# Reordering of the query and key columns of the QKV weight and bias moved from the host into the setup splits on ScalarE and VectorE

A Trainium2 kernel in raw Bass, reviewed for correctness before it was run.

## The reference

~~~python
import numpy as np
import jax
import jax.numpy as jnp
def _softmax(x, axis=-1):
    return jax.nn.softmax(x, axis=axis)
def _gelu(x):
    return jax.nn.gelu(x, approximate=True)
def _silu(x):
    return jax.nn.silu(x)
def _sigmoid(x):
    return jax.nn.sigmoid(x)
def _layernorm(x, axis=-1, eps=1e-05):
    m = jnp.mean(x, axis=axis, keepdims=True)
    v = jnp.var(x, axis=axis, keepdims=True)
    return (x - m) / jnp.sqrt(v + eps)
def _scatter_add(tgt, idx, src, axis=0):
    return tgt.at[idx].add(src)
def _segment_sum(src, seg, n):
    return jax.ops.segment_sum(src, seg, n)
kernel_name = 'mk_sandwich_d1_jaxref_r8_2447eb'
def setup_inputs(seed: int=0):
    np.random.seed(seed)
    _w = jnp.asarray
    def _L0_attn_setup():
        import jax, jax.numpy as jnp
        import numpy as np
        EMBED_DIM = 256
        N_HEADS = 16
        HEAD_DIM = EMBED_DIM // N_HEADS
        B, T = (2, 256)
        def rope(x, pos):
            half = HEAD_DIM // 2
            freqs = 10000.0 ** (-jnp.arange(half, dtype=jnp.float32) / half)
            theta = pos[:, None].astype(jnp.float32) * freqs[None, :]
            sin = jnp.sin(theta)[None, None, :, :]
            cos = jnp.cos(theta)[None, None, :, :]
            x1 = x[..., 0::2]
            x2 = x[..., 1::2]
            return jnp.concatenate([x1 * cos - x2 * sin, x1 * sin + x2 * cos], axis=-1)
        key = jax.random.key(seed)
        k1, k2, k3, k4, k5 = jax.random.split(key, 5)
        bound_qkv = 1.0 / np.sqrt(EMBED_DIM)
        return {'x': jax.random.normal(k1, (B, T, EMBED_DIM), dtype=jnp.float32), 'w_qkv': jax.random.uniform(k2, (3 * EMBED_DIM, EMBED_DIM), minval=-bound_qkv, maxval=bound_qkv), 'b_qkv': jax.random.uniform(k3, (3 * EMBED_DIM,), minval=-bound_qkv, maxval=bound_qkv), 'w_out': jax.random.uniform(k4, (EMBED_DIM, EMBED_DIM), minval=-bound_qkv, maxval=bound_qkv), 'b_out': jax.random.uniform(k5, (EMBED_DIM,), minval=-bound_qkv, maxval=bound_qkv)}
    _L0_attn_in = _L0_attn_setup()
    def _L0_ffn_setup():
        import jax, jax.numpy as jnp
        import numpy as np
        B, S, D, H = (4, 256, 256, 1024)
        def fwht(x):
            orig_shape = x.shape
            n = orig_shape[-1]
            x = x.reshape(-1, n)
            h = 1
            while h < n:
                xb = x.reshape(-1, n // (2 * h), 2, h)
                a = xb[:, :, 0, :]
                b = xb[:, :, 1, :]
                x = jnp.stack([a + b, a - b], axis=2).reshape(-1, n)
                h *= 2
            scale = jnp.asarray(1.0 / np.sqrt(n), dtype=x.dtype)
            return (x * scale).reshape(orig_shape)
        key = jax.random.key(seed)
        kx, k1, k2, k3 = jax.random.split(key, 4)
        x = jax.random.normal(kx, (B, S, D), dtype=jnp.float32)
        W1 = jax.random.normal(k1, (H, D), dtype=jnp.float32) * (1.0 / np.sqrt(D))
        W2 = jax.random.normal(k2, (D, H), dtype=jnp.float32) * (1.0 / np.sqrt(H))
        W3 = jax.random.normal(k3, (H, D), dtype=jnp.float32) * (1.0 / np.sqrt(D))
        return {'x': x, 'W1': W1, 'W2': W2, 'W3': W3}
    _L0_ffn_in = _L0_ffn_setup()
    _d = {'L0_attn_x': _L0_attn_in['x'], 'L0_attn_w_qkv': _L0_attn_in['w_qkv'], 'L0_attn_b_qkv': _L0_attn_in['b_qkv'], 'L0_attn_w_out': _L0_attn_in['w_out'], 'L0_attn_b_out': _L0_attn_in['b_out'], 'L0_ffn_W1': _L0_ffn_in['W1'], 'L0_ffn_W2': _L0_ffn_in['W2'], 'L0_ffn_W3': _L0_ffn_in['W3']}
    _x0 = _d['L0_attn_x']
    _d['L0_attn_x'] = jax.random.normal(jax.random.fold_in(jax.random.key(seed), 1), (4, 512, 256), dtype=_x0.dtype)
    del _x0
    return _d
def reference(L0_attn_x, L0_attn_w_qkv, L0_attn_b_qkv, L0_attn_w_out, L0_attn_b_out, L0_ffn_W1, L0_ffn_W2, L0_ffn_W3):
    def _L0_attn_ref(x, w_qkv, b_qkv, w_out, b_out):
        import jax, jax.numpy as jnp
        import numpy as np
        EMBED_DIM = 256
        N_HEADS = 16
        HEAD_DIM = EMBED_DIM // N_HEADS
        B, T = (2, 256)
        def rope(x, pos):
            half = HEAD_DIM // 2
            freqs = 10000.0 ** (-jnp.arange(half, dtype=jnp.float32) / half)
            theta = pos[:, None].astype(jnp.float32) * freqs[None, :]
            sin = jnp.sin(theta)[None, None, :, :]
            cos = jnp.cos(theta)[None, None, :, :]
            x1 = x[..., 0::2]
            x2 = x[..., 1::2]
            return jnp.concatenate([x1 * cos - x2 * sin, x1 * sin + x2 * cos], axis=-1)
        Bn, Tn, D = x.shape
        qkv = x @ w_qkv.T + b_qkv
        q, k, v = jnp.split(qkv, 3, axis=-1)
        def reshape(t):
            return t.reshape(Bn, Tn, N_HEADS, HEAD_DIM).transpose(0, 2, 1, 3)
        q, k, v = map(reshape, (q, k, v))
        pos = jnp.arange(Tn)
        q = rope(q, pos)
        k = rope(k, pos)
        scale = HEAD_DIM ** (-0.5)
        attn = jnp.einsum('bhqd,bhkd->bhqk', q, k) * scale
        causal = jnp.triu(jnp.ones((Tn, Tn), dtype=bool), k=1)
        attn = jnp.where(causal[None, None], -jnp.inf, attn)
        attn = jax.nn.softmax(attn, axis=-1)
        out = jnp.einsum('bhqk,bhkd->bhqd', attn, v)
        out = out.transpose(0, 2, 1, 3).reshape(Bn, Tn, D)
        return out @ w_out.T + b_out
    def _L0_ffn_ref(x, W1, W2, W3):
        import jax, jax.numpy as jnp
        import numpy as np
        B, S, D, H = (4, 256, 256, 1024)
        def fwht(x):
            orig_shape = x.shape
            n = orig_shape[-1]
            x = x.reshape(-1, n)
            h = 1
            while h < n:
                xb = x.reshape(-1, n // (2 * h), 2, h)
                a = xb[:, :, 0, :]
                b = xb[:, :, 1, :]
                x = jnp.stack([a + b, a - b], axis=2).reshape(-1, n)
                h *= 2
            scale = jnp.asarray(1.0 / np.sqrt(n), dtype=x.dtype)
            return (x * scale).reshape(orig_shape)
        up_gate = jnp.einsum('bsd,hd->bsh', x, W1)
        up_lin = jnp.einsum('bsd,hd->bsh', x, W3)
        hidden = jax.nn.silu(up_gate) * up_lin
        hidden = fwht(hidden)
        out = jnp.einsum('bsh,dh->bsd', hidden, W2)
        return out
    x = L0_attn_x
    x = x + _layernorm(_L0_attn_ref(_layernorm(x, axis=-1), L0_attn_w_qkv, L0_attn_b_qkv, L0_attn_w_out, L0_attn_b_out), axis=-1)
    x = x + _layernorm(_L0_ffn_ref(_layernorm(x, axis=-1), L0_ffn_W1, L0_ffn_W2, L0_ffn_W3), axis=-1)
    return x
_drawn_inputs = setup_inputs
def setup_inputs(seed=0):
    import zlib
    import numpy as np
    out = dict(_drawn_inputs(seed))
    spreads = {}
    factors = {}
    for name, (base, spread) in spreads.items():
        noise = np.random.default_rng([zlib.crc32(name.encode()), seed]).standard_normal(out[name].shape)
        drawn = base * np.exp(spread * noise) if base else spread * noise
        out[name] = jnp.asarray(drawn.astype(out[name].dtype))
    for name, factor in factors.items():
        out[name] = (out[name] * factor).astype(out[name].dtype)
    return out
~~~

## The kernel before

This version passed the check below.

Parts that the change does not touch are left out, as marked.

~~~python
from contextlib import ExitStack
import concourse.bass as bass
from concourse import mybir
F32 = mybir.dt.float32
F32R = mybir.dt.float32r
BF16 = mybir.dt.bfloat16
ALU = mybir.AluOpType
ACT = mybir.ActivationFunctionType
AX = mybir.AxisListType
BATCHES, TOKENS, DIM, HIDDEN, HEADS = 4, 512, 256, 1024, 16
HEAD = DIM // HEADS
P = 128
TILES = TOKENS // P
CH = DIM // P
HCH = HIDDEN // P
PAIRS = HEADS // 2
GROUPS = HEADS // 4
HALF = HEAD // 2
EPS = 1e-5
X_BANK = [0, 1, 2, 5]
H_BANK = [5, 3, 5, 3]
N_BANK = [5, 7, 5, 7]
Y_BANK = [6, 4]
PV_LAG = 6
SCALE = HEAD ** -0.5
W2_SCALE = HIDDEN ** -0.5
HEAD_ROWS = 3 * HEAD
QK_ROWS = 2 * HEAD_ROWS
MAX_ROWS = 2 * HEADS
KEY_COL = [0, 512, 1024, 896]
P_COLS = 1280
TAIL = 6
MAIN = HEADS - TAIL
TURNS = [(qt, 0, HEADS) for qt in range(TILES - 1)] + [(TILES - 1, 0, MAIN), (TILES - 1, MAIN, HEADS)]
N_TURNS = len(TURNS)
UNITS = []
# ... lines 37 to 39 left out
N_SCORES = len(UNITS)
# ... lines 41 to 43 left out
N_UNITS = len(UNITS) - TAIL - 1
TAIL_UNITS = range(N_UNITS, len(UNITS))
SCORE_NO = [sum(u[0] == "scores" for u in UNITS[:n]) for n in range(len(UNITS))]
TAIL_BANKS = [6 + n % 2 for n in range(TAIL)] + [7]
TAIL_AFTER = {3: (0, 2), 4: (2, 4), 5: (4, 6), 8: (6, 7)}
TAIL_COPY_AFTER = {6: 5, 8: 6}
DOWN_AFTER = 1
# ... lines 51 to 53 left out
def unit_banks(early):
    banks = [4 + n % 2 for n in range(min(early, N_UNITS))]
    order = [0, 1, 2, 3, 4, 5]
    banks += [order[n % 6] for n in range(N_UNITS - len(banks))]
    return banks[:-1] + [5] + TAIL_BANKS
MIX = """o0 o1 d0 d1 n0 n1 q0 l0 l1 e0 c0 o2 d2 y0 o3 s0 n2 y1 l2 d3 s1 n3 y2 v0 l3 q1 r0 y3 s2 s3 e1 c1 t0
    v1 e2 c2 q2 R0 r1 R1 w0 R2 R3 t1 q3 w1 r2 e3 c3 N0 N1 N2 t2 r3 N3 t3 H0 L0 H1 L1 H2 L2 H3 L3 u0 u1
    u2 u3""".split()
FIRST_MIX = "e0 c0 q0 e1 c1 q1 r0 q2 t0 r1 e2 c2 q3 t1 e3 c3 r2 t2 r3 t3".split()
MIX_LAST = """o0 o1 d0 d1 n0 n1 l0 l1 o2 d2 y0 s0 n2 o3 y1 l2 d3 s1 n3 y2 v0 l3 y3 s2 s3 v1 R0 R1 w0 R2 R3 w1 N0
    N1 N2 N3 H0 L0 H1 L1 H2 L2 H3 L3 u0 u1 u2 u3""".split()
def feed_forward_steps(units_after):
    steps, units = [], iter(range(N_UNITS if units_after else 0))
# ... lines 67 to 91 left out
    z += [("final", 0, t) for t in range(TILES)]
    return steps + rest + z, early
UNITS_AFTER = [(0, 0, 0), (3, 2, 0), (2, 3, 0), (4, 1, 0), (4, 2, 0), (4, 4, 0), (4, 4, 0), (4, 0, 0), (0, 0, 1)]
STEPS, EARLY_UNITS = feed_forward_steps(UNITS_AFTER)
STEPS_LAST, _ = feed_forward_steps(None)
UNIT_BANKS = unit_banks(EARLY_UNITS)
FIRST_UNIT_BANKS = [4 + n % 4 for n in range(N_UNITS - 1)] + [5] + TAIL_BANKS
PROBS = 10
FIRST_SELECTOR = [None, 0, 2, 9]
FIRST_TRANSFORM = [-1, -1, -1, -1, -1, 4, 8, 13]
FIRST_W2_PARTS = [14, 19]
ROOT_AFTER = 5
EARLY_SEND = (False, False)
NORMS = {"x": range(4), "y0": range(2), "y1": range(2, 4), "h0": range(2), "h1": range(2, 4),
         "z0": range(2), "z1": range(2, 4)}
LN_STEPS = {n: 2 * len(r) + 1 for n, r in NORMS.items()}
def layer_kernel(nc, x, w_qkv, b_qkv, w_out, b_out, w1, w3, w2, rope, hadamard, eye, mask, selector, out):
    ctx = ExitStack()
    with ctx:
        def sb(name, shape, dt=F32):
            return ctx.enter_context(nc.sbuf_tensor(name, shape, dt))
        def sem(name):
            return ctx.enter_context(nc.semaphore(name))
        wqkv_s = sb("wqkv_s", [P, 2, CH, 3 * DIM], F32R)
        wo_s = sb("wo_s", [P, 2, CH, DIM], F32R)
        w1_s = sb("w1_s", [P, 2, CH, HIDDEN], F32R)
        w3_s = sb("w3_s", [P, 2, CH, HIDDEN], F32R)
        w2_s = sb("w2_s", [P, 2, HCH, DIM], F32R)
        bias_s = sb("bias_s", [P, 4 * DIM], F32R)
        sixty_fourth = sb("sixty_fourth", [P, P], F32R)
        rope_t = sb("rope_t", [P, TILES, 2, 2 * HALF])
        ident = sb("ident", [P, P])
        ident_r = sb("ident_r", [P, P], F32R)
        mask_row = sb("mask_row", [P, TOKENS], BF16)
        q_t = sb("q_t", [P, 2, PAIRS, TOKENS // 2], F32R)
        k_t = sb("k_t", [P, 2, 2, PAIRS, TOKENS // 2], F32R)
        xt = q_t[:, 0, :, :].rearrange("p (s c u) t -> p s c (u t)", s=2, c=CH)
        v_t = sb("v_t", [P, TILES, HEADS, 2 * HEAD])
        def arena(name, words):
            start = nc.sbuf_base
            sb(name, [P, words])
            def place(tensor, shape, dt=F32, word=0):
# ... lines 134 to 136 left out
                assert word + words_used // (2 if dt == BF16 else 1) <= words
                return nc.alloc_sbuf_tensor_at(tensor, shape, dt, offset=start + 4 * word)
            return place
        place = arena("attend_arena", PROBS * P_COLS)
        probs = place("probs", [P, PROBS, P_COLS])
# ... lines 142 to 146 left out
        hid_s = place("hid_s", [P, 2, 2, TOKENS], F32R, word=7680)
        raw_bias = place("raw_bias", [P, 4 * DIM], word=9216)[:, :]
        bias_h = place("bias_h", [P, 4 * DIM], F32R, word=10240)[:, :]
        raw_wqkv = place("raw_wqkv", [P, CH * 3 * DIM], word=6656)[:, :]
        raw_wo = place("raw_wo", [P, CH * DIM], word=8192)[:, :]
        had = place("had", [P, P], word=11264)[:, :]
        had_s = place("had_s", [P, 2, P], F32R, word=11264 + P)
        mask_f = place("mask_f", [P, P], word=11264 + 3 * P)[:, :]
        sel = place("sel", [P, HEADS], word=11264 + 4 * P)[:, :]
        masked_scores = place("masked_scores", [P, 2, TOKENS], BF16, word=11264 + 4 * P + HEADS)
        place = arena("turned_arena", 2 * CH * TOKENS)
        xt2 = place("xt2", [P, 2, CH, TOKENS], F32R)
        raw_w1 = place("raw_w1", [P, CH * HIDDEN])[:, :]
        o_t = sb("o_t", [P, GROUPS, TOKENS])
        xa = sb("xa", [P, TILES, DIM])
        xy = sb("xy", [P, 2, TILES, DIM])
        xr, y = xy[:, 0, :, :], xy[:, 1, :, :]
        raw_w2 = o_t[:, :, :].rearrange("p a b -> p (a b)")
        raw_w3 = xy[:, :, :, :].rearrange("p a b c -> p (a b c)")
        maxima = sb("maxima", [P, 2, HEADS])
        max_s = sb("max_s", [P, 2, 2, HEADS], F32R)
        recip = sb("recip", [P, 2, HEADS])
        stats = {n: sb("stats_" + n, [P, len(r), 6]) for n, r in NORMS.items()}
        mv = {n: sb("mv_" + n, [P, len(r), 2]) for n, r in NORMS.items()}
        minus_half = sb("minus_half", [P, TILES])
        spare = sb("spare", [P, 1])
        rstd = {n: sb("rstd_" + n, [P, TILES]) for n in ("x", "y", "h", "z")}
        shift = {n: sb("shift_" + n, [P, TILES]) for n in ("x", "y", "h", "z")}
        scratch = nc.dram_tensor("qk_scratch", [2, 2, 2, 3, P, TOKENS // 2], F32, kind="Internal").ap()
        q_words, k_words = q_t[:, :, :, :].bitcast(F32), k_t[:, :, :, :, :].bitcast(F32)
        ps = ctx.enter_context(nc.psum_tensor("ps", [P, 8, 512], F32))
        names = """x_in w_qkv_in eye_in selector_in bias_in const_in w2_in w_in xr_in
            scratch_in scratch_in_late qk_in qk_in_late out_sent
            split_h split_l w2_h w2_l made_sel zeroed eyes_made half_made mask_made bias_h bias_l had_made
            transformed transformed_h transformed_l ones_made
            var_x var_y0 var_y1 var_h0 var_h1 var_z0 var_z1 ln_x ln_y0 ln_y1 ln_h0 ln_h1 ln_z0 ln_z1
            root_x root_y0 root_y1 root_h0 root_h1 root_z0 root_z1
            norm_x turned_x xt_h xt_l qk_done v_done qk_copied v_copied roped_c roped_s rotated
            turned_qk qk_h qk_l cutting scored maxed max_h max_l max_turned rows_in
            st_done exp_done masked pv_done o_copied
            turned_o recips normed turned_n on_h on_l y_done resid norm_h turned_h xt2_h xt2_l
            up_done silu_done hidden hid_h hid_l down_half down_done norm_z final""".split()
        S = {n: sem("s_" + n) for n in names}
        block = ctx.enter_context(nc.Block())
        def bank(n, cols=512):
            return ps[:, n, 0:cols]
        def triple(eng, o, lhs, rhs, first, last, skip=False):
            for n, (i, j) in enumerate(((0, 0), (0, 1), (1, 0))):
                ins = eng.matmul(o, lhs(i), rhs(j), start=first and n == 0, stop=last and n == 2,
                                 skip_group_check=skip)
            return ins
        @block.sync
        def _(sp):
            def load_x(b):
                xv = x[bass.ds(b * TOKENS, TOKENS), :].rearrange("(t p) d -> p t d", p=P)
                sp.dma_start(xa[:, :, :], xv).then_inc(S["x_in"], 16)
            def load_xr(b):
                xv = x[bass.ds(b * TOKENS, TOKENS), :].rearrange("(t p) d -> p t d", p=P)
                sp.dma_start(xr, xv).then_inc(S["xr_in"], 16)
            def pack_qk(b, early_send):
                def halves(half):
                    return slice(half * TOKENS // 2, (half + 1) * TOKENS // 2)
                def send(half):
                    done = S["scratch_in" if half == 0 else "scratch_in_late"]
                    c = halves(half)
                    rows = scratch[half].rearrange("s e j r t -> r (s e) j t")
                    def store_rows(part, blocks, term):
                        sp.dma_start(rows[:, blocks, term, :], qk_s[:, part, blocks, c].bitcast(F32)).then_inc(done, 16)
                    sp.wait_ge(S["qk_h"], b * TILES + (half + 1) * TILES // 2)
                    store_rows(0, slice(0, 2 * CH), 0)
                    store_rows(0, slice(CH, 2 * CH), 2)
                    store_rows(0, slice(0, CH), 1)
                    sp.wait_ge(S["qk_l"], b * TILES + (half + 1) * TILES // 2)
                    store_rows(1, slice(CH, 2 * CH), 1)
                    store_rows(1, slice(0, CH), 2)
                def fetch_k(half):
                    sp.wait_ge(S["scratch_in" if half == 0 else "scratch_in_late"], (b + 1) * 80)
                    for e in range(2):
                        sp.dma_start(k_words[HEAD_ROWS * e:HEAD_ROWS * e + HEAD_ROWS, half, e, :, :].rearrange("r a t -> r (a t)"),
                                     scratch[half, 1, e].rearrange("j (p a) t -> (j p) (a t)", a=PAIRS))\
                          .then_inc(S["qk_in" if half == 0 else "qk_in_late"], 16)
                def fetch_q(half):
                    sp.dma_start(q_words[0:QK_ROWS, half, :, :].rearrange("r a t -> r (a t)"),
                                 scratch[half, 0].rearrange("e j (p a) t -> (e j p) (a t)", a=PAIRS))\
                      .then_inc(S["qk_in" if half == 0 else "qk_in_late"], 16)
                send(0)
# ... lines 233 to 242 left out
            def store(b):
                for half in range(2):
                    tiles = slice(2 * half, 2 * half + 2)
                    sp.wait_ge(S["final"], b * TILES + 2 * half + 2)
                    ov = out[bass.ds(b * TOKENS + half * (TOKENS // 2), TOKENS // 2), :].rearrange("(t p) d -> p t d", p=P)
                    sp.dma_start(ov, y[:, tiles, :]).then_inc(S["out_sent"], 16)
            sp.dma_start(sel[QK_ROWS:P, :], selector).then_inc(S["selector_in"], 16)
            load_x(0)
            sp.dma_start(raw_wqkv.rearrange("p (c n) -> p c n", c=CH),
                         w_qkv.rearrange("(c p) n -> p c n", p=P)).then_inc(S["w_qkv_in"], 16)
            sp.dma_start(ident[:, :], eye).then_inc(S["eye_in"], 16)
            sp.dma_start(raw_bias[:, 0:3 * DIM], b_qkv.partition_broadcast(P)).then_inc(S["bias_in"], 16)
            sp.dma_start(raw_bias[:, 3 * DIM:], b_out.partition_broadcast(P)).then_inc(S["bias_in"], 16)
            sp.dma_start(had, hadamard).then_inc(S["const_in"], 16)
            sp.dma_start(raw_w2.rearrange("p (c n) -> p c n", c=HCH),
# ... lines 258 to 260 left out
            sp.dma_start(mask_f, mask).then_inc(S["const_in"], 16)
            for w, raw in ((w_out, raw_wo), (w1, raw_w1), (w3, raw_w3)):
                sp.dma_start(raw.rearrange("p (c n) -> p c n", c=CH), w.rearrange("(c p) n -> p c n", p=P))\
                  .then_inc(S["w_in"], 16)
            sp.wait_ge(S["zeroed"], 2)
            pack_qk(0, EARLY_SEND[0])
            load_x(1)
            sp.wait_ge(S["split_l"], 4)
            load_xr(0)
            pack_qk(1, EARLY_SEND[1])
# ... lines 271 to 282 left out
        def _(pe):
            def turn_x(b, t):
                pe.wait_ge(S["norm_x"], b * TILES + t + 1)
                for c in range(CH):
                    ins = pe.transpose(ps[:, X_BANK[t], c * P:c * P + P], xa[:, t, c * P:c * P + P], ident[:, :])
                ins.then_inc(S["turned_x"], 1)
            def qkv(b, t):
# ... lines 290 to 294 left out
                lhs = lambda c: (lambda s: xt[:, s, c, t * P:t * P + P])
                for c in range(CH):
                    triple(pe, ps[:, t % 2, :], lhs(c), lambda s: wqkv_s[:, s, c, 0:2 * DIM], c == 0, False)
                pe.matmul(ps[:, t % 2, :], sixty_fourth[:, :], bias_s[:, 0:2 * DIM], start=False, stop=True)\
                  .then_inc(S["qk_done"], 1)
                if t:
                    pe.wait_ge(S["v_copied"], b * TILES + t)
                for c in range(CH):
                    triple(pe, ps[:, 2, 0:DIM], lhs(c), lambda s: wqkv_s[:, s, c, 2 * DIM:3 * DIM], c == 0, False)
                pe.matmul(ps[:, 2, 0:DIM], sixty_fourth[:, :], bias_s[:, 2 * DIM:3 * DIM], start=False, stop=True)\
                  .then_inc(S["v_done"], 1)
            def turn_qk(b, t):
# ... lines 307 to 312 left out
            def queries(h, qt, first, stop):
                return q_t[first:stop, qt // 2, h // 2, (qt % 2) * P:(qt % 2) * P + P]
            def score_unit(b, n, banks):
                kind, qt, heads = UNITS[n]
# ... lines 317 to 425 left out
            def turn_h(b, t):
# ... lines 427 to 431 left out
                ins.then_inc(S["turned_h"], 1)
            def mix(b, order):
                for m in order:
                    t = int(m[1]) if m[1:].isdigit() else 0
# ... lines 436 to 488 left out
            for t in range(TILES):
                turn_x(0, t)
            pe.wait_ge(S["split_l"], 1)
            pe.wait_ge(S["bias_h"], 2)
            pe.wait_ge(S["bias_l"], 1)
            mix(-1, FIRST_MIX)
# ... lines 495 to 507 left out
            pe.wait_ge(S["ones_made"], 1)
            pe.wait_ge(S["split_l"], 4)
            pe.wait_ge(S["transformed_l"], 1)
            for b in range(BATCHES - 1):
# ... lines 512 to 518 left out
        def _(act):
            def high(b, t, turned, src, dst, done):
                act.wait_ge(S[turned], b * TILES + t + 1)
                act.activation(dst, src, ACT.Copy).then_inc(S[done], 1)
            def two(src):
                return src.rearrange("p (c n) -> p c n", n=P)
            def xt_high(b, t):
                high(b, t, "turned_x", two(ps[:, X_BANK[t], 0:DIM]), xt[:, 0, :, t * P:t * P + P], "xt_h")
            def qk_high(b, t):
                high(b, t, "turned_qk", two(ps[:, 7, :]), qk_s[:, 0, :, t * P:t * P + P], "qk_h")
            def copy_qkv(b, t):
                act.wait_ge(S["qk_done"], b * TILES + t + 1)
                if t >= 2:
                    act.wait_ge(S["roped_s"], b * TILES + t - 1)
                    act.wait_ge(S["roped_c"], b * TILES + t - 1)
                act.activation(qk_b[:, t % 2, :], bank(t % 2), ACT.Copy).then_inc(S["qk_copied"], 1)
                act.wait_ge(S["v_done"], b * TILES + t + 1)
                act.activation(v_t[:, t, :, 0:HEAD], ps[:, 2, 0:DIM].rearrange("p (h d) -> p h d", h=HEADS), ACT.Copy)\
                   .then_inc(S["v_copied"], 1)
            def exps(b, h):
# ... lines 539 to 548 left out
            def hid_high(b, a):
                act.wait_ge(S["hidden"], b * HCH + a + 1)
                if a >= 2:
                    act.wait_ge(S["down_done"], b * HCH + a - 1)
                act.activation(hid_s[:, a % 2, 0, :], gate[:, a % 2, :], ACT.Copy).then_inc(S["hid_h"], 1)
            def score_unit(b, n, banks):
                kind, turn, heads = UNITS[n]
                if kind == "turn":
                    qt, first, stop = TURNS[turn]
                    act.wait_ge(S["max_turned"], b * N_TURNS + turn + 1)
                    for pairs in (slice(first // 2, first // 2 + 1), slice(first // 2 + 1, stop // 2)):
                        act.activation(q_t[QK_ROWS:P, qt // 2, pairs, (qt % 2) * P:(qt % 2) * P + P],
                                       ps[0:MAX_ROWS, banks[n], 0:P].unsqueeze(1)
                                       .broadcast_to([MAX_ROWS, pairs.stop - pairs.start, P]),
                                       ACT.Copy).then_inc(S["rows_in"], 1)
                    return
                turn = turn_of(UNITS[n])
                if turn is not None:
                    qt, first, stop = TURNS[turn]
                    act.wait_ge(S["maxed"], b * N_SCORES + SCORE_NO[n] + 1)
                    if qt >= 2:
                        act.wait_ge(S["max_turned"], b * N_TURNS + (qt - 1 if first == 0 else turn))
                    act.activation(max_s[:, qt % 2, 0, first:stop], maxima[:, qt % 2, first:stop], ACT.Copy)\
                       .then_inc(S["max_h"], 1)
            def mix(b, order):
                for m in order:
                    t = int(m[1]) if m[1:].isdigit() else 0
                    if m[0] == "q":
                        copy_qkv(b + 1, t)
                    elif m[0] == "r":
                        qk_high(b + 1, t)
                    elif m[0] == "n":
                        high(b, t, "turned_n", two(ps[:, N_BANK[t], 0:DIM]), xt2[:, 0, :, t * P:t * P + P], "on_h")
                    elif m == "N0":
                        act.activation(spare[:, :], minus_half[:, 0:1], ACT.Silu)
                    elif m[0] == "H":
                        high(b, t, "turned_h", two(ps[:, H_BANK[t], 0:DIM]), xt2[:, 0, :, t * P:t * P + P], "xt2_h")
                    elif m == "u3":
                        silu(b, 0)
            def feed_forward(b, steps):
                for kind, n, i in steps:
                    if kind == "up" and i == 3:
                        silu(b, n)
                        if n == HCH - 1:
                            act.activation(spare[:, :], minus_half[:, 0:1], ACT.Exp)
                    elif kind == "gate":
                        hid_high(b, n)
                    elif kind == "unit":
                        score_unit(b + 1, n, UNIT_BANKS)
            def split(w, raw):
                act.activation(w[:, 0, :, :].rearrange("p c n -> p (c n)"), raw, ACT.Copy).then_inc(S["split_h"], 1)
            def select(n):
                rows = sel[QK_ROWS:P, :].rearrange("r (a e) -> r e a", e=2)[:, n % 2, :]
                act.activation(k_t[QK_ROWS:P, n // 2, n % 2, :, :], rows.unsqueeze(2).broadcast_to([MAX_ROWS, PAIRS, TOKENS // 2]),
                               ACT.Copy).then_inc(S["made_sel"], 1)
            act.wait_ge(S["selector_in"], 16)
            select(0)
            act.wait_ge(S["w_qkv_in"], 16)
            split(wqkv_s, raw_wqkv)
            act.wait_ge(S["bias_in"], 32)
            act.activation(bias_h, raw_bias, ACT.Copy).then_inc(S["bias_h"], 1)
            act.activation(bias_s[0:P // 2, :], raw_bias[0:P // 2, :], ACT.Copy)
            act.wait_ge(S["eye_in"], 16)
            act.activation(sixty_fourth[:, :], ident[:, :], ACT.Identity, scale=0.0, bias=2.0 / P).then_inc(S["bias_h"], 1)
            for t in range(TILES):
                xt_high(0, t)
            act.wait_ge(S["w2_in"], 16)
            act.activation(w2_s[:, 0, :, :].rearrange("p c n -> p (c n)"), raw_w2, ACT.Copy).then_inc(S["w2_h"], 1)
            mix(-1, FIRST_MIX)
            act.wait_ge(S["w_in"], 48)
            split(w1_s, raw_w1)
            split(wo_s, raw_wo)
            split(w3_s, raw_w3)
            for n in range(N_UNITS):
                score_unit(0, n, FIRST_UNIT_BANKS)
                if n in FIRST_SELECTOR:
                    select(FIRST_SELECTOR.index(n))
                if n == FIRST_W2_PARTS[0]:
                    act.wait_ge(S["transformed"], HCH)
                    act.activation(w2_s[:, 0, :, :].rearrange("p c n -> p (c n)"),
                                   ps[:, 0:4, :].rearrange("p a n -> p (a n)"), ACT.Copy, scale=W2_SCALE)\
                       .then_inc(S["transformed_h"], 1)
            def iteration(b, order, steps):
                for h in range(HEADS):
                    exps(b, h)
                    if h in TAIL_COPY_AFTER:
                        score_unit(b, TAIL_UNITS[TAIL_COPY_AFTER[h]], UNIT_BANKS if b else FIRST_UNIT_BANKS)
                if order is MIX:
                    for t in range(TILES):
                        xt_high(b + 1, t)
                mix(b, order)
                feed_forward(b, steps)
            act.sem_inc(S["norm_z"], TILES)
            for b in range(BATCHES - 1):
                iteration(b, MIX, STEPS)
            iteration(BATCHES - 1, MIX_LAST, STEPS_LAST)
        @block.gpsimd
        def _(pool):
            def root(b, which):
                tiles = slice(NORMS[which][0], NORMS[which][-1] + 1)
                r, s = rstd[which[0]][:, tiles], shift[which[0]][:, tiles]
                pool.wait_ge(S["var_" + which], (b + 1) * LN_STEPS[which])
# ... lines 651 to 658 left out
            def rope_products(b, t):
                pool.wait_ge(S["qk_copied"], b * TILES + t + 1)
                src = qk_b[:, t % 2, :].rearrange("p (s e n) -> p s e n", e=2, n=HALF * PAIRS)
                tab = rope_t[:, t, :, :].rearrange("p a (e i) -> p a e i", e=2)
                if t >= 1:
                    pool.wait_ge(S["rotated"], b * TILES + t)
                o = rot_s.rearrange("p (s e i a) -> p s e i a", e=2, i=HALF, a=PAIRS)
                for e in range(2):
                    ins = pool.tensor_tensor(o[:, :, e, :, :], src[:, :, 1 - e, :].rearrange("p s (i a) -> p s i a", a=PAIRS),
                                             tab[:, 1, e, :].unsqueeze(1).unsqueeze(3).broadcast_to([P, 4, HALF, PAIRS]), ALU.mult)
                ins.then_inc(S["roped_s"], 1)
            def hid_low(b, a):
                pool.wait_ge(S["hid_h"], b * HCH + a + 1)
                pool.tensor_tensor(hid_s[:, a % 2, 1, :], gate[:, a % 2, :], hid_s[:, a % 2, 0, :].bitcast(F32),
                                   ALU.subtract).then_inc(S["hid_l"], 1)
            def max_low(b, n):
                turn = turn_of(UNITS[n])
                if turn is not None:
                    qt, first, stop = TURNS[turn]
                    pool.wait_ge(S["max_h"], b * N_TURNS + turn + 1)
                    pool.tensor_tensor(max_s[:, qt % 2, 1, first:stop], maxima[:, qt % 2, first:stop],
                                       max_s[:, qt % 2, 0, first:stop].bitcast(F32), ALU.subtract).then_inc(S["max_l"], 1)
            def cut(b, h):
                pool.wait_ge(S["exp_done"], b * HEADS + h + 1)
# ... lines 683 to 688 left out
                pool.affine_select(out=v, in_=v, compare_op=ALU.is_ge, fill=0.0, base=0,
                                   pattern=[[1, P]], channel_multiplier=-1).then_inc(S["masked"], 1)
            def iteration(b, order, steps):
                for h in range(HEADS):
                    cut(b, h)
                    if h in TAIL_COPY_AFTER:
                        max_low(b, TAIL_UNITS[TAIL_COPY_AFTER[h]])
                    if h == ROOT_AFTER and order is MIX:
                        root(b + 1, "x")
                for m in order:
                    if m[0] == "e":
                        rope_products(b + 1, int(m[1]))
# ... lines 701 to 714 left out
            for m in FIRST_MIX:
                if m[0] == "e":
                    rope_products(0, int(m[1]))
            for n, (w, raw) in enumerate(((wo_s, raw_wo), (w3_s, raw_w3))):
                pool.wait_ge(S["split_h"], n + 3)
                pool.tensor_tensor(w[:, 1, :, :].rearrange("p c n -> p (c n)"), raw,
                                   w[:, 0, :, :].rearrange("p c n -> p (c n)").bitcast(F32), ALU.subtract)\
                    .then_inc(S["split_l"], 1)
            for n in range(N_UNITS):
                max_low(0, n)
# ... lines 725 to 728 left out
        def _(dve):
# ... lines 730 to 738 left out
            def low(b, t, ready, src, h, dst, done):
                dve.wait_ge(S[ready], b * TILES + t + 1)
                dve.tensor_tensor(dst, src, h.bitcast(F32), ALU.subtract).then_inc(S[done], 1)
            def two(src):
                return src.rearrange("p (c n) -> p c n", n=P)
            def xt_low(b, t):
                c = slice(t * P, t * P + P)
# ... lines 746 to 761 left out
            def score_unit(b, n, banks):
                kind, qt, heads = UNITS[n]
                if kind == "turn":
                    return
                dve.wait_ge(S["scored"], b * N_SCORES + SCORE_NO[n] + 1)
                if qt >= 2 and heads[0] == 0:
# ... lines 768 to 779 left out
            def norm_x(b):
                dve.wait_ge(S["ln_x"], b + 1)
                for t in range(TILES):
                    dve.tensor_scalar(xa[:, t, :], xa[:, t, :], rstd["x"][:, t:t + 1], shift["x"][:, t:t + 1],
                                      ALU.mult, ALU.subtract).then_inc(S["norm_x"], 1)
            def sums(b, t):
                if t == 0:
# ... lines 787 to 796 left out
            def projected(t):
                return ps[:, Y_BANK[t // 2], (t % 2) * DIM:(t % 2) * DIM + DIM]
            def mix(b, order):
                for m in order:
                    t = int(m[1]) if m[1:].isdigit() else 0
                    c = slice(t * P, t * P + P)
                    if m[0] == "c":
                        rope_cos(b + 1, t)
# ... lines 805 to 830 left out
                    elif m[0] == "N":
                        dve.wait_ge(S["ln_h%d" % (t // 2)], b + 1)
                        dve.tensor_scalar(y[:, t, :], xr[:, t, :], rstd["h"][:, t:t + 1], shift["h"][:, t:t + 1],
                                          ALU.mult, ALU.subtract).then_inc(S["norm_h"], 1)
                    elif m[0] == "L":
                        low(b, t, "xt2_h", two(ps[:, H_BANK[t], 0:DIM]), xt2[:, 0, :, c], xt2[:, 1, :, c], "xt2_l")
            def feed_forward(b, steps):
                for kind, n, i in steps:
# ... lines 839 to 855 left out
                                                 scalar=rstd["z"][:, i:i + 1], in1=xr[:, i, :],
                                                 op0=ALU.mult, op1=ALU.add).then_inc(S["norm_z"], 1)
                    elif kind == "final":
                        dve.wait_ge(S["norm_z"], (b + 1) * TILES + i + 1)
                        dve.tensor_scalar(y[:, i, :], y[:, i, :], shift["z"][:, i:i + 1], None, ALU.subtract)\
                           .then_inc(S["final"], 1)
            def layer_x(b):
                dve.wait_ge(S["x_in"], (b + 1) * 16)
                for t in range(TILES):
                    tile_stats("x", t, xa[:, t, :])
                variance(b, "x")
            def iteration(b, order, steps):
                if b == 0:
                    for n in TAIL_UNITS:
                        score_unit(b, n, FIRST_UNIT_BANKS)
                if order is MIX:
                    layer_x(b + 1)
                copy_o(b, 0)
                if order is MIX:
                    norm_x(b + 1)
                copy_o(b, 1)
                copy_o(b, 2)
                if order is MIX:
                    for t in range(TILES):
                        xt_low(b + 1, t)
                copy_o(b, 3)
                mix(b, order)
                feed_forward(b, steps)
            def split(w, raw, n):
                dve.wait_ge(S["split_h"], n)
                dve.tensor_tensor(w[:, 1, :, :].rearrange("p c n -> p (c n)"), raw,
                                  w[:, 0, :, :].rearrange("p c n -> p (c n)").bitcast(F32), ALU.subtract)\
                   .then_inc(S["split_l"], 1)
            dve.memset(k_t[0:QK_ROWS, 1, :, :, :].bitcast(F32), 0.0).then_inc(S["zeroed"], 1)
            dve.memset(v_t[:, :, :, HEAD:2 * HEAD], 1.0).then_inc(S["ones_made"], 1)
            layer_x(0)
            split(wqkv_s, raw_wqkv, 1)
            norm_x(0)
            dve.wait_ge(S["bias_h"], 1)
            for t in range(TILES):
                xt_low(0, t)
            dve.tensor_tensor(bias_s[P // 2:P, :], raw_bias[P // 2:P, :], bias_h[P // 2:P, :].bitcast(F32), ALU.subtract)\
               .then_inc(S["bias_l"], 1)
            dve.wait_ge(S["const_in"], 48)
            dve.tensor_copy(had_s[:, 0, :], had).then_inc(S["had_made"], 1)
            dve.tensor_scalar(had_s[:, 1, :], had, -1.0, None, ALU.mult).then_inc(S["had_made"], 1)
            dve.wait_ge(S["w2_h"], 1)
            dve.tensor_tensor(w2_s[:, 1, :, :].rearrange("p c n -> p (c n)"), raw_w2,
                              w2_s[:, 0, :, :].rearrange("p c n -> p (c n)").bitcast(F32), ALU.subtract)\
               .then_inc(S["w2_l"], 1)
            mix(-1, FIRST_MIX)
            dve.tensor_copy(ident_r[:, :], ident[:, :]).then_inc(S["eyes_made"], 1)
            dve.memset(mask_row[:, 0:TOKENS - P], 0.0).then_inc(S["mask_made"], 1)
            dve.tensor_copy(mask_row[:, TOKENS - P:], mask_f).then_inc(S["mask_made"], 1)
            dve.wait_ge(S["mask_made"], 2)
            split(w1_s, raw_w1, 2)
            for n in range(N_UNITS):
                score_unit(0, n, FIRST_UNIT_BANKS)
                if n == FIRST_W2_PARTS[1]:
                    dve.wait_ge(S["transformed_h"], 1)
                    dve.scalar_tensor_tensor(out=w2_s[:, 1, :, :].rearrange("p c n -> p (c n)"),
                                             in0=ps[:, 0:4, :].rearrange("p a n -> p (a n)"), scalar=W2_SCALE,
                                             in1=w2_s[:, 0, :, :].rearrange("p c n -> p (c n)").bitcast(F32),
                                             op0=ALU.mult, op1=ALU.subtract).then_inc(S["transformed_l"], 1)
            for b in range(BATCHES - 1):
                iteration(b, MIX, STEPS)
            iteration(BATCHES - 1, MIX_LAST, STEPS_LAST)
def kernel(**inputs):
    import numpy as np
    import concourse.bacc as bacc
    from concourse.bass_utils import run_bass_kernel_spmd
    nc = bacc.Bacc("TRN2", target_bir_lowering=False, num_devices=1)
    g = {k.split("L0_")[1]: np.asarray(v) for k, v in inputs.items()}
    order = np.arange(3 * DIM).reshape(3, PAIRS, 2, HALF, 2)
    order = np.concatenate([order[:2].transpose(0, 2, 4, 3, 1).reshape(-1), order[2].reshape(-1)])
    theta = np.arange(TOKENS, dtype=np.float32)[:, None] * (
        np.float32(10000.0) ** (-np.arange(HALF, dtype=np.float32) / np.float32(HALF)))[None, :]
    cos, sin = np.cos(theta), np.sin(theta)
    had = np.array([[1.0]], np.float32)
    while had.shape[0] < P:
        had = np.block([[had, had], [had, -had]]).astype(np.float32)
    sel = np.zeros((2, HEADS, HEADS), np.float32)
    sel[:] = -np.eye(HEADS, dtype=np.float32)
    arrays = {
        "x": g["attn_x"].reshape(BATCHES * TOKENS, DIM),
        "w_qkv": g["attn_w_qkv"][order].T,
        "b_qkv": g["attn_b_qkv"][order],
        "w_out": g["attn_w_out"].T,
        "b_out": g["attn_b_out"],
        "w1": g["ffn_W1"].T,
        "w3": g["ffn_W3"].T,
        "w2": g["ffn_W2"].T,
        "rope": np.concatenate([cos, cos, -sin, sin], axis=1).astype(np.float32),
        "hadamard": had,
        "eye": np.eye(P, dtype=np.float32),
        "mask": np.triu(np.full((P, P), -1e30, np.float32), 1),
        "selector": sel.reshape(2 * HEADS, HEADS),
    }
    arrays = {f"in_{k}": np.ascontiguousarray(v) for k, v in arrays.items()}
    args = [nc.dram_tensor(k, a.shape, mybir.dt.from_np(a.dtype), kind="ExternalInput").ap() for k, a in arrays.items()]
    out = nc.dram_tensor("out_0", (BATCHES * TOKENS, DIM), F32, kind="ExternalOutput").ap()
    layer_kernel(nc, *args, out)
    r = run_bass_kernel_spmd(nc, [arrays], core_ids=[0])
    return np.asarray(r.results[0]["out_0"]).reshape(BATCHES, TOKENS, DIM)
~~~

## The change

The host now hands over the query and key columns with whole heads together, each as its even elements followed by its odd ones. The kernel brings them into the element-major order that the rope and the packing of heads need. The setup instructions that split the weight and the bias into a rounded high part and a low remainder read their raw input through the permuted view `by_element`, so the reorder needs no pass of its own over the weights. The value columns and the output bias keep their order and are split as plain blocks.

~~~diff
--- before.py
+++ after.py
@@ -189,8 +189,10 @@
         S = {n: sem("s_" + n) for n in names}
         block = ctx.enter_context(nc.Block())
         def bank(n, cols=512):
             return ps[:, n, 0:cols]
+        def by_element(w):
+            return w.rearrange("p (a e n) -> p e n a", a=PAIRS, e=2)
         def triple(eng, o, lhs, rhs, first, last, skip=False):
             for n, (i, j) in enumerate(((0, 0), (0, 1), (1, 0))):
                 ins = eng.matmul(o, lhs(i), rhs(j), start=first and n == 0, stop=last and n == 2,
                                  skip_group_check=skip)
@@ -603,12 +605,20 @@
                                ACT.Copy).then_inc(S["made_sel"], 1)
             act.wait_ge(S["selector_in"], 16)
             select(0)
             act.wait_ge(S["w_qkv_in"], 16)
-            split(wqkv_s, raw_wqkv)
+            raw = raw_wqkv.rearrange("p (c n) -> p c n", c=CH)
+            for c in range(CH):
+                for side in range(2):
+                    n = slice(side * DIM, side * DIM + DIM)
+                    act.activation(wqkv_s[:, 0, c, n].rearrange("p (e n a) -> p e n a", e=2, a=PAIRS), by_element(raw[:, c, n]), ACT.Copy)
+            act.activation(wqkv_s[:, 0, :, 2 * DIM:], raw[:, :, 2 * DIM:], ACT.Copy).then_inc(S["split_h"], 1)
             act.wait_ge(S["bias_in"], 32)
-            act.activation(bias_h, raw_bias, ACT.Copy).then_inc(S["bias_h"], 1)
-            act.activation(bias_s[0:P // 2, :], raw_bias[0:P // 2, :], ACT.Copy)
+            for side in range(2):
+                n = slice(side * DIM, side * DIM + DIM)
+                act.activation(bias_h[:, n].rearrange("p (e n a) -> p e n a", e=2, a=PAIRS), by_element(raw_bias[:, n]), ACT.Copy)
+            act.activation(bias_h[:, 2 * DIM:], raw_bias[:, 2 * DIM:], ACT.Copy).then_inc(S["bias_h"], 1)
+            act.activation(bias_s[0:P // 2, :], bias_h[0:P // 2, :].bitcast(F32), ACT.Copy)
             act.wait_ge(S["eye_in"], 16)
             act.activation(sixty_fourth[:, :], ident[:, :], ACT.Identity, scale=0.0, bias=2.0 / P).then_inc(S["bias_h"], 1)
             for t in range(TILES):
                 xt_high(0, t)
@@ -888,14 +898,26 @@
                    .then_inc(S["split_l"], 1)
             dve.memset(k_t[0:QK_ROWS, 1, :, :, :].bitcast(F32), 0.0).then_inc(S["zeroed"], 1)
             dve.memset(v_t[:, :, :, HEAD:2 * HEAD], 1.0).then_inc(S["ones_made"], 1)
             layer_x(0)
-            split(wqkv_s, raw_wqkv, 1)
+            dve.wait_ge(S["split_h"], 1)
+            raw = raw_wqkv.rearrange("p (c n) -> p c n", c=CH)
+            for c in range(CH):
+                for side in range(2):
+                    n = slice(side * DIM, side * DIM + DIM)
+                    dve.tensor_tensor(wqkv_s[:, 1, c, n].rearrange("p (e n a) -> p e n a", e=2, a=PAIRS), by_element(raw[:, c, n]),
+                                      wqkv_s[:, 0, c, n].rearrange("p (e n a) -> p e n a", e=2, a=PAIRS).bitcast(F32), ALU.subtract)
+            dve.tensor_tensor(wqkv_s[:, 1, :, 2 * DIM:], raw[:, :, 2 * DIM:], wqkv_s[:, 0, :, 2 * DIM:].bitcast(F32), ALU.subtract)\
+               .then_inc(S["split_l"], 1)
             norm_x(0)
             dve.wait_ge(S["bias_h"], 1)
             for t in range(TILES):
                 xt_low(0, t)
-            dve.tensor_tensor(bias_s[P // 2:P, :], raw_bias[P // 2:P, :], bias_h[P // 2:P, :].bitcast(F32), ALU.subtract)\
+            for side in range(2):
+                n = slice(side * DIM, side * DIM + DIM)
+                dve.tensor_tensor(bias_s[P // 2:P, n].rearrange("p (e n a) -> p e n a", e=2, a=PAIRS), by_element(raw_bias[P // 2:P, n]),
+                                  bias_h[P // 2:P, n].rearrange("p (e n a) -> p e n a", e=2, a=PAIRS).bitcast(F32), ALU.subtract)
+            dve.tensor_tensor(bias_s[P // 2:P, 2 * DIM:], raw_bias[P // 2:P, 2 * DIM:], bias_h[P // 2:P, 2 * DIM:].bitcast(F32), ALU.subtract)\
                .then_inc(S["bias_l"], 1)
             dve.wait_ge(S["const_in"], 48)
             dve.tensor_copy(had_s[:, 0, :], had).then_inc(S["had_made"], 1)
             dve.tensor_scalar(had_s[:, 1, :], had, -1.0, None, ALU.mult).then_inc(S["had_made"], 1)
@@ -925,10 +947,10 @@
     import concourse.bacc as bacc
     from concourse.bass_utils import run_bass_kernel_spmd
     nc = bacc.Bacc("TRN2", target_bir_lowering=False, num_devices=1)
     g = {k.split("L0_")[1]: np.asarray(v) for k, v in inputs.items()}
-    order = np.arange(3 * DIM).reshape(3, PAIRS, 2, HALF, 2)
-    order = np.concatenate([order[:2].transpose(0, 2, 4, 3, 1).reshape(-1), order[2].reshape(-1)])
+    order = np.arange(3 * DIM).reshape(3, HEADS, HALF, 2)
+    order = np.concatenate([order[:2].transpose(0, 1, 3, 2).reshape(-1), order[2].reshape(-1)])
     theta = np.arange(TOKENS, dtype=np.float32)[:, None] * (
         np.float32(10000.0) ** (-np.arange(HALF, dtype=np.float32) / np.float32(HALF)))[None, :]
     cos, sin = np.cos(theta), np.sin(theta)
     had = np.array([[1.0]], np.float32)
~~~

## The check

The check is the build for the chip, then a run in the instruction-level simulator with its race detector on. The run must end, and the outputs must be finite and agree with the reference within bounds. The ways it can end:

A. it passes
B. a data race: two accesses to the same memory (SBUF, PSUM or DRAM) that nothing orders, a PSUM bank conflict among them
C. a semaphore race: a wait that different increments can meet, or an increment or clear that is not ordered with a wait and can change what the wait sees
D. deadlock or hang: instructions wait on each other for ever, whether the build finds the cycle, the simulator stops, or the run times out
E. NaN or inf turns up in an output or on the way
F. wrong values: finite, but they differ from the reference by more than the check allows
G. a read of memory that was never written or still holds another tile's data, or an access out of bounds
H. the build refuses the kernel: no space, an operand or instruction that the hardware rules do not allow, or a check of the builder such as low-precision accumulation
I. the chip stops the program with an error

## The review, before the run

**Layout.** The old host order of a 256-column side was (head parity, rope half, i, pair). The new one is (head, rope half, i), with head = 2·pair + parity. `by_element` reads "(a e n) -> e n a" with a=8, e=2, n=16, so n = 8·half + i. The destination view "(e n a)" puts an element at 128·e + 8·n + a, which is the old order exactly. The weight and the bias use the same `order`, and V and `b_out` are untouched. Safe.

**Shapes and dtypes.** The permuted operands have three free dimensions (2, 16, 8) with source steps 16, 1 and 32. `rope_products` already uses three free dimensions. Every write into an F32R tensor in the changed lines is a ScalarE or VectorE output, and reads back go through `.bitcast(F32)`, as before. Both inputs of the bias subtraction start at partition 64. Safe.

**Coverage.** The weight takes CH × 2 blocks of 256 columns plus one instruction for columns 512 to 767 of both chunks. `bias_h` takes 0 to 255, 256 to 511 and 512 to 1023. The low half of `bias_s` is written over the same three ranges, and its high half in one instruction. Nothing stays unwritten.

**Semaphore counts.** The ScalarE weight split still adds one to `split_h`, on its last instruction, and the VectorE part adds one to `split_l`. `bias_h` goes to 1 after the third bias piece and to 2 after `sixty_fourth`; `bias_l` goes to 1. The waits (`split_h` 1, `split_l` 1, `bias_h` 1 and 2, `bias_l` 1) still match.

An increment on the last of several instructions was already trusted on an in-order engine. `bias_s[0:P // 2, :]` had no increment of its own and was covered by the one on `sixty_fourth`.

**Weight across engines.** VectorE waits for `split_h` before it reads `wqkv_s[:, 0, ...]`, and PE waits for `split_l`. The low-part instructions on VectorE read only ScalarE results and the raw DMA data, never one another's output. Safe.

**Bias on ScalarE: least trust.** The old code made both copies from DMA data: `act.activation(bias_s[0:P // 2, :], raw_bias[0:P // 2, :], ACT.Copy)`. The source is now `bias_h[0:P // 2, :].bitcast(F32)`. Those bytes are written by the three ScalarE instructions directly in front.

The last of the three carries `.then_inc(S["bias_h"], 1)`, but ScalarE does not wait for it. The preceding `act.wait_ge(S["bias_in"], 32)` covers only the DMAs into `raw_bias`. The following `act.wait_ge(S["eye_in"], 16)` comes after the read. VectorE has `dve.wait_ge(S["bias_h"], 1)`; the engine that reads first has no such wait.

Queue order starts the read after the writers, but does not make their writes visible. The Trainium skill's VectorE page reports stale same-engine reads after writes without a semaphore, including a ScalarE accumulator output used by the next instruction.

The kernel follows that rule elsewhere. VectorE increments `mask_made` twice and then runs `dve.wait_ge(S["mask_made"], 2)` itself. Its `final` step waits on `norm_z`, which VectorE's own write of `y` increments.

The overlap is 64 partitions by 1024 columns. The third writer, columns 512 to 1023, is directly adjacent to the reader. A detector that demands completion before a dependent read should report a write of `bias_h` against its read. Values alone may still come out right if the simulator executes in program order. `act.wait_ge(S["bias_h"], 1)` before the copy would close the gap.

**Arena reuse.** `raw_wqkv`, `raw_bias` and `bias_h` keep their offsets and sizes, and their last readers still increment `split_l` and `bias_l`. No PSUM bank is touched.

**Numerics.** Rounding an already rounded `bias_h` again changes nothing, so the high and low parts still sum to the bias.

A 0.17, B 0.75, C 0.01, D 0.01, E 0.005, F 0.015, G 0.01, H 0.025, I 0.005.

Forecast: B.

## The result

The version failed with a data race.

~~~text
RaceCondition: Single-core race (core 0)
READ(bias_h_57) without proper synchronization with prior op WRITE(bias_h_57) which is Activation instruction #7, but this READ is only synchronized with Activation instructions through #0.
Prior Instruction I-3660 : ACT Activation wait:S[s_bias_in]>=32 out=[dt.float32r@bias_h_57_set:[[1024, 128], [1, 256]]] in=[dt.float32@raw_bias_56_set:[[1024, 128], [1, 32], [32, 8]], 0, 1, 0] func=ActivationFunctionType.Copy 
Current Instruction I-3663 : ACT Activation out=[dt.float32r@bias_s_set:[[1024, 64], [1, 1024]]] in=[dt.float32@bias_h_57_set:[[1024, 64], [1, 1024]], 0, 1, 0] func=ActivationFunctionType.Copy 
~~~

## The repair

A later version passed the same check. Against the failing version:

~~~diff
--- before.py
+++ after.py
@@ -611,18 +611,19 @@
                 for side in range(2):
                     n = slice(side * DIM, side * DIM + DIM)
                     act.activation(wqkv_s[:, 0, c, n].rearrange("p (e n a) -> p e n a", e=2, a=PAIRS), by_element(raw[:, c, n]), ACT.Copy)
             act.activation(wqkv_s[:, 0, :, 2 * DIM:], raw[:, :, 2 * DIM:], ACT.Copy).then_inc(S["split_h"], 1)
             act.wait_ge(S["bias_in"], 32)
             for side in range(2):
                 n = slice(side * DIM, side * DIM + DIM)
                 act.activation(bias_h[:, n].rearrange("p (e n a) -> p e n a", e=2, a=PAIRS), by_element(raw_bias[:, n]), ACT.Copy)
             act.activation(bias_h[:, 2 * DIM:], raw_bias[:, 2 * DIM:], ACT.Copy).then_inc(S["bias_h"], 1)
+            act.wait_ge(S["bias_h"], 1)
             act.activation(bias_s[0:P // 2, :], bias_h[0:P // 2, :].bitcast(F32), ACT.Copy)
             act.wait_ge(S["eye_in"], 16)
             act.activation(sixty_fourth[:, :], ident[:, :], ACT.Identity, scale=0.0, bias=2.0 / P).then_inc(S["bias_h"], 1)
             for t in range(TILES):
                 xt_high(0, t)
             act.wait_ge(S["w2_in"], 16)
             act.activation(w2_s[:, 0, :, :].rearrange("p c n -> p (c n)"), raw_w2, ACT.Copy).then_inc(S["w2_h"], 1)
             mix(-1, FIRST_MIX)
             act.wait_ge(S["w_in"], 48)
~~~

## Why

The fault is the changed source of one copy on ScalarE: `act.activation(bias_s[0:P // 2, :], bias_h[0:P // 2, :].bitcast(F32), ACT.Copy)`. Before the change it read `raw_bias`, which only DMAs write, and `act.wait_ge(S["bias_in"], 32)` had already waited for those. Now it reads `bias_h`, which ScalarE itself writes in the three instructions directly in front.

None of those writes is waited for before the read. The third carries `.then_inc(S["bias_h"], 1)`, but ScalarE had no wait on that semaphore. `act.wait_ge(S["eye_in"], 16)` comes after the read and counts a DMA.

The message can be counted out. The ScalarE instructions up to this point are one in `select(0)`, four weight blocks (two values of `c` times two of `side`) and one for the value columns. That makes six, so the bias block with `side` 0 is the seventh, which is "Activation instruction #7".

The printed operands agree. The prior instruction writes 256 columns of `bias_h` from a permuted view of `raw_bias` and holds the wait `S[s_bias_in]>=32`, as the first instruction after that wait would. The current one is I-3663, three later. I-3661 and I-3662 fit the block with `side` 1 and the piece from column 512.

The words "only synchronized with Activation instructions through #0" mean that no wait before the read orders any earlier ScalarE write. By the same count the other two writers were unordered too; the tool names one pair.

The first writer covers columns 0 to 255 on 128 partitions. The reader covers columns 0 to 1023 on 64 partitions, so the overlap is 64 by 256.

The repair is one added line, `act.wait_ge(S["bias_h"], 1)`, between the third writer and the copy. In ScalarE's code the only increment of `bias_h` ahead of it is on that third writer. The second increment, on `sixty_fourth`, comes later in the same queue and cannot meet the wait early.

The increment fires when the third write completes. The first two writes are ahead of it in ScalarE's in-order queue, and the detector accepted that as covering them. The producer stands before the waiter, so the wait cannot deadlock. The waits elsewhere, VectorE's for 1 and PE's for 2, see the same counts as before.

This cures the fault: the read now starts after its source is complete. Every other line of the repair's diff is context. The host `order`, `by_element`, the weight blocks and VectorE's low parts stay as they were, and the repaired version passed with them.

Not settled: whether the failing version would have given wrong values, since the run stopped at the race. Reading `raw_bias` through `by_element` in pieces would also avoid the dependency, but that is not run.

## On a chip

It could do harm: the VectorE page of the Trainium skill reports stale data on trn2 when an instruction reads what the same engine has just written without a semaphore, including a ScalarE accumulator output used as the next operation's scale. A plain ScalarE copy reading the three writes before it is not measured there, so whether this read would return stale bytes is open. If it did, the high half of the bias in `bias_s` would be wrong with no error raised by anything in the code.

## The review in hindsight

The review was right. The deciding step was to ask, for the copy whose source had changed, which engine writes the new source and which wait covers that write. It found "The last of the three carries `.then_inc(S["bias_h"], 1)`, but ScalarE does not wait for it" and ruled out the waits on `bias_in` and `eye_in` one by one.

The wait it proposed is the line that the repair added. It stressed the third writer as adjacent to the reader, while the tool named the first. All three were unordered, so this does not weaken the finding.

## What to carry to other kernels

When an edit replaces an operand loaded by DMA with one computed on the same engine, the old DMA wait no longer covers the read. Look for a wait on the producer's completion between the producer and the reader, even when both sit next to each other in one engine's queue. An increment on the producer orders nothing for its own engine until that engine waits on it, or on a later increment that was itself ordered behind it.
